# Transformer block with latent attention and a routed expert feed-forward layer

A Trainium2 kernel in raw Bass, and a series of changes to it. Each change is traced through the code, then its result is given.

Each of the five engines runs its own instruction stream, and semaphores placed by hand are all that orders them. The PE loop over `n` interleaves row-maximum scores (`nat`), transposed scores (`scores`), value sums (`weigh`) and the projection tasks (`pre_task`, `post_task`) of neighbouring batches. In that loop the tasks share the PSUM bank `misc`: PE raises `misc_filled` once per task, the reader on ScalarE or VectorE raises `misc_free` once, and the next task waits for that count. SyncE moves the bf16 splits of queries and keys through DRAM into the double-buffered `qst` and `kst`, while `keep_clock` issues a spare matmul into `misc` when the last task lies at least three passes back. VectorE then sorts the router scores into masks, and the feed-forward loop runs over 64 tiles with `bank`, `stp` and `obank`.

## The inputs

The reference program's inputs, by name, type and shape:

~~~text
L0_attn_x: float32 [4, 512, 128]
L0_attn_Wd_q_w: float32 [128, 64]
L0_attn_Wd_q_b: float32 [64]
L0_attn_Wu_q_w: float32 [64, 128]
L0_attn_Wu_q_b: float32 [128]
L0_attn_Wq_r_w: float32 [64, 128]
L0_attn_Wq_r_b: float32 [128]
L0_attn_Wk_r_w: float32 [128, 128]
L0_attn_Wk_r_b: float32 [128]
L0_attn_Wd_kv_w: float32 [128, 64]
L0_attn_Wd_kv_b: float32 [64]
L0_attn_Wu_k_w: float32 [64, 128]
L0_attn_Wu_k_b: float32 [128]
L0_attn_Wu_v_w: float32 [64, 128]
L0_attn_Wu_v_b: float32 [128]
L0_attn_Wo_w: float32 [128, 128]
L0_attn_Wo_b: float32 [128]
L0_ffn_Wr: float32 [128, 64]
L0_ffn_br: float32 [64]
L0_ffn_Wup: float32 [64, 128, 32]
L0_ffn_bup: float32 [64, 32]
L0_ffn_Wgate: float32 [64, 128, 32]
L0_ffn_bgate: float32 [64, 32]
L0_ffn_Wdown: float32 [64, 32, 128]
L0_ffn_bdown: float32 [64, 128]
~~~

## The kernel

This version passes the check below. Parts that the changes do not touch are left out, as marked.

~~~python
from contextlib import ExitStack
import concourse.bass as bass
from concourse import mybir
F32 = mybir.dt.float32
BF16 = mybir.dt.bfloat16
I32 = mybir.dt.int32
ALU = mybir.AluOpType
ACT = mybir.ActivationFunctionType
AX = mybir.AxisListType.X
P = 128
B, S, D = 4, 512, 128
NT = S // P
H, HD = 16, 8
LAT = 64
E, HE = 64, 32
GRP, TOPK = 64, 16
TOK = B * S
BUDGET = TOK // GRP * TOPK
HALF = TOK // 2
NB = HALF // GRP
RUN = S // 2
NE = E * HE // P
EPT = P // HE
SCALE = 1.0 / float(H + LAT + LAT) ** 0.5
EPS = 1e-5
QROWS = 48
MROWS = 2
KST = QROWS + MROWS
NPRE, NPOST = 9, 7
NQ = 4
UQ = 2 * NT
NQUAD = B * NQ
ST_LAG = 28
PV_LAG = 5
PT = 8
SORT = [(m, d) for m in (2 ** k for k in range(1, 11)) for d in [0] + [m >> j for j in range(2, 11) if m >> j]]
STAGES_RUN = sum(m <= 256 for m, _ in SORT)
STAGES_PAIR = sum(m <= 512 for m, _ in SORT)
SLOTS = 16 * NQUAD + ST_LAG + 2 * PV_LAG + 2
EARLY = 3 * NE
EARLY_FIRST, EARLY_DIGIT, EARLY_COUNT = 30, 1, 2
DIRECT = 5
DIGITS = 8
WD, WKR, WKRS, WR, WO = 0, 128, 256, 384, 448
WUQ, WQR, WQRS = 0, 128, 256
WUK, WUV = 0, 128
CBD, CCQ, CAQ, CBQ, CCK, CAK, CBK, CUP, CGT = 0, 1, 2, 3, 4, 5, 6, 7, 23
KID, KCOS, KSIN = 0, 128, 640
KTRI, KBLK, KH01, KPAIR, KOTHER, KNEXT, KONE = 0, 128, 256, 384, 512, 640, 768
KEND = 896
def pre_base(b):
    return b * NPRE + max(b - 2, 0) * NPOST
def post_base(b):
    return min(b + 3, B) * NPRE + b * NPOST
def pre_slot(b, k):
    return 64 * (b - 1) + 8 + 3 * k if b else k - NPRE
POST_AT = [34, 37, 40, 43, 51, 54, 61]
def post_slot(b, k):
    return 64 * (b + 1) + POST_AT[k]
def nat_use(n):
    return n + max(0, (n + 12) // 16 - 1)
def mt_use(g):
    return min(16 * (g + 1) + 4, 16 * NQUAD) + g
def build(nc, x, wa, wb, cols, rows, wup, wgate, wdown, bdown, trig, cst, selc, kdig, out):
    ctx = ExitStack()
    with ctx:
        def sb(name, shape, dt=F32):
            return ctx.enter_context(nc.sbuf_tensor(name, shape, dt))
        def sem(name):
            return ctx.enter_context(nc.semaphore(name))
        parts_dram = nc.dram_tensor("parts_dram", (B, 2, 2, 3 * 8, 8 * S), BF16, kind="Internal").ap()
# ... lines 72 to 141 left out
        def tiles(flat, first, count):
            return [flat[:, S * k:S * k + S] for k in range(first, first + count)]
# ... lines 144 to 153 left out
        bank = [ctx.enter_context(nc.psum_tensor(f"bank{i}", [P, 512], F32)) for i in range(2)]
        stp = ctx.enter_context(nc.psum_tensor("stp", [P, 2, 2, S], F32))
        obank = ctx.enter_context(nc.psum_tensor("obank", [P, S], F32))
        misc = ctx.enter_context(nc.psum_tensor("misc", [P, 512], F32))
# ... lines 158 to 204 left out
        pool_step = sem("pool_step")
        def pre_bank(b, k):
            if b:
                return misc[:, :]
            return (misc[:, :], bank[0][:, :], bank[1][:, :], stp[:, 0, 0], stp[:, 0, 1], stp[:, 1, 0],
                    stp[:, 1, 1], obank[:, :], misc[:, :])[k]
        block = ctx.enter_context(nc.Block())
        def h2(q, g1):
            return 4 * (q // 2) + 2 * g1 + q % 2
        @block.sync
        def _(sp):
            sp.dma_start(xin[:, 0], x[0].rearrange("(p i) d -> p i d", i=NT)).then_inc(loaded_x[0], 16)
            for dst, src in ((trig_s[:, KCOS:], trig[:, KCOS:]), (rows_s[:, :], rows[0].partition_broadcast(P))):
                sp.dma_start(dst, src).then_inc(loaded_w, 16)
            for b in range(1, B):
                sp.dma_start(xin[:, b], x[b].rearrange("(p i) d -> p i d", i=NT)).then_inc(loaded_x[b], 16)
            for dst, src in ((wup_s[:, :], wup), (wgate_s[:, :], wgate),
                             (wdown_s[:, :, :], wdown.rearrange("p (n d) -> p n d", n=NE)),
                             (bdown_s[:, :], bdown), (selc_s[0:96, :], selc), (cst_s[:, :], cst),
                             (kdig_s[:, :, :], kdig.rearrange("p (s k) -> p s k", k=16))):
                sp.dma_start(dst, src).then_inc(loaded_ffn, 16)
            def stack(b):
                for a in range(2):
                    sp.wait_ge(parts_ready, 2 * b + a + 1)
                    for hp in range(2):
                        sp.dma_start(parts_dram[b, a, hp].rearrange("(c d) (h t) -> (d h) c t", c=3, h=8),
                                     parts[64 * hp:64 * hp + 64, a]).then_inc(parts_stored[b], 16)
                    sp.wait_ge(parts_stored[b], 32 * (a + 1))
                    if b < 2:
                        sp.wait_ge(vzero, 1)
                    if b >= 2 and a == 0:
                        sp.wait_ge(st_filled, 32 * (b - 1))
                    for hp in range(2):
                        for r0, reps in ((0, 3), (24, 2), (40, 1)):
                            r = 64 * hp + r0
                            if a == 0:
                                sp.dma_start(qst[r:r + 8 * reps, b % 2],
                                             parts_dram[b, 0, hp, 0:8 * reps].rearrange("r (h t) -> r h t", h=8))\
                                  .then_inc(stacks_ready[b % 2], 16)
                            else:
                                part = 3 - reps
                                src = parts_dram[b, 1, hp, 8 * part:8 * part + 8]
                                sp.dma_start(kst[r:r + 8 * reps, b % 2],
                                             src.unsqueeze(0).broadcast_to([reps, 8, 8 * S]))\
                                  .then_inc(stacks_ready[b % 2], 16)
            def mrows(g):
                b, q = divmod(g, NQ)
                sp.wait_ge(nat_free, mt_use(g) + 1)
                for p in range(MROWS):
                    for hp in range(2):
                        a = h2(q, 0)
                        r, m = 64 * hp + QROWS + p, 4 * p + 2 * hp
                        sp.dma_start(qst[r:r + 1, b % 2, a:a + 3:2, :], mts[m:m + 2, g % 2, :])\
                          .then_inc(mrows_ready[g % 2], 16)
            stack(0)
            for b in range(B):
                for q in range(NQ):
                    if q == 2 and b + 1 < B:
                        stack(b + 1)
                    mrows(NQ * b + q)
            sp.wait_ge(swap_in, 1)
            for k in range(2):
                sp.dma_start(other[64 * k:64 * k + 64, :], ping[0][64 - 64 * k:128 - 64 * k, :]).then_inc(swapped, 16)
            sp.wait_ge(fsp_ready, 1)
            for half in range(2):
                tok = msf.rearrange("e (b h t) -> e b h t", b=B, h=2)[:, :, half]
                sp.dma_start(tok, ping[0][64 * half:64 * half + 64, :].rearrange("e (b t) -> e b t", b=B))\
                  .then_inc(fs_ready, 16)
            for part in range(3):
                if part:
                    sp.wait_ge(fsp_ready, 1 + part)
                for half in range(2):
                    for eg in range(2):
                        r = 64 * half + 32 * eg
                        tok = fs[32 * part:32 * part + 32, eg].rearrange("e (b h t) -> e b h t", b=B, h=2)[:, :, half]
                        sp.dma_start(tok, fsp[r:r + 32, part].rearrange("e (b t) -> e b t", b=B)).then_inc(fs_ready, 16)
            for blk in range(B):
                sp.wait_ge(y_ready, blk + 1)
                sp.dma_start(out[blk].rearrange("(p i) d -> p i d", i=NT), y_s[:, blk % 2])\
                  .then_inc(stored[blk % 2], 16)
            for k in range(2):
                sp.wait_ge(stored[k], 16 * B // 2)
        @block.gpsimd
        def _(pool):
            steps = [0]
            def link(ins):
                steps[0] += 1
                ins.then_inc(pool_step, 1)
                pool.wait_ge(pool_step, steps[0])
            def rsqrt(k):
                pool.wait_ge(var_ready, k + 1)
                pool.tensor_tensor(rstd[:, :], vare[:, :], half_neg[:, :], ALU.pow).then_inc(rstd_ready, 1)
            link(pool.memset(half_neg[:, :], -0.5))
            rsqrt(0)
            pool.wait_ge(loaded_w, 96)
            pool.tensor_copy(identb[:, :], ident).then_inc(consts_ready, 1)
            pool.memset(vaug[:, :, :, :, :], 0.0).then_inc(pool_step, 1)
            steps[0] += 1
            pool.memset(kst[:, :, :, :], 1.0).then_inc(vzero, 1)
            pool.wait_ge(pool_step, steps[0])
            v = vaug[:, :, :, :, :].rearrange("p a k (f j) c -> p (a k f) j c", j=2)
            for j in range(2):
                pool.memset(v[:, :, j, 16 * j + 8:16 * j + 9], 1.0).then_inc(vzero, 1)
            def split(b):
                for a in range(2):
                    pool.wait_ge(misc_free, pre_base(b) + 5 + 3 * a)
                    link(pool.tensor_tensor(rope[:, a, 2], rope[:, a, 2], rope[:, a, 1], ALU.add))
                    pool.wait_ge(parts_stored[b - 1], 64)
                    link(pool.tensor_copy(parts[:, a, 0], rope[:, a, 2]))
                    link(pool.tensor_tensor(rope[:, a, 1], rope[:, a, 2], parts[:, a, 0], ALU.subtract))
                    link(pool.tensor_copy(parts[:, a, 1], rope[:, a, 1]))
                    pool.tensor_tensor(parts[:, a, 2], rope[:, a, 1], parts[:, a, 1], ALU.subtract)\
                        .then_inc(parts_ready, 1)
            def residual(b):
                pool.wait_ge(loaded_x[b], 16)
                if b:
                    pool.wait_ge(misc_free, post_base(b - 1) + 4)
                pool.tensor_tensor(xbo[:, :, :], xin[:, b],
                                   rows_s[:, 128:256].unsqueeze(1).broadcast_to([P, NT, P]), ALU.add)\
                    .then_inc(xbo_ready, 1)
            k = 1
            for b in range(B + 2):
                if b < B:
                    if b:
                        rsqrt(k)
                        k += 1
                        split(b)
                if b == 0:
                    residual(0)
                if 2 <= b:
                    rsqrt(k)
                    k += 1
                    if b - 1 < B:
                        residual(b - 1)
            pool.wait_ge(loaded_ffn, 112)
            pool.tensor_copy(sel_s[:, :], selc_s[0:96, :]).then_inc(consts_ready, 1)
            pool.wait_ge(pv_done, NT * NQUAD)
            pool.wait_ge(parts_stored[B - 1], 64)
            pool.wait_ge(misc_free, post_base(B - 1) + NPOST)
            for t in range(EARLY):
                pool.wait_ge(silu_done, t + 1)
                pool.wait_ge(gate_out, t + 1)
                pool.tensor_tensor(early_u[t], act_s[:, t % 2], u_s[:, t % 2], ALU.mult).then_inc(early_done, 1)
        @block.scalar
        def _(act):
            def pre_task(b, k):
                base = pre_base(b) + k + 1
                if k == 0:
                    act.wait_ge(misc_filled, base)
                    if b:
                        act.wait_ge(misc_free, base - 1)
                    nc.scalar.activation(xnT[:, :].rearrange("d (p i) -> d i p", i=NT),
                                         pre_bank(b, k).rearrange("d (i p) -> d i p", i=NT), ACT.Copy)\
                        .then_inc(misc_free, 1)
                if k == 1:
                    act.wait_ge(misc_filled, base)
                    nc.scalar.activation(ctT[:, :], pre_bank(b, k), ACT.Identity, bias=cols_s[:, CBD:CBD + 1])\
                        .then_inc(misc_free, 1)
            def post_task(b, k):
                base = post_base(b) + k + 1
                if k == 2:
                    act.wait_ge(misc_filled, base)
                    nc.scalar.activation(otT[:, :, :], misc[:, :], ACT.Copy).then_inc(misc_free, 1)
                if k == 4:
                    act.wait_ge(misc_filled, base)
                    nc.scalar.activation(x2T[:, S * b:S * b + S].rearrange("d (p i) -> d i p", i=NT),
                                         misc[:, :].rearrange("d (i p) -> d i p", i=NT), ACT.Copy)\
                        .then_inc(misc_free, 1)
                if k == 6:
                    act.wait_ge(misc_filled, base)
                    nc.scalar.activation(scT[:, RUN * b:RUN * b + RUN], misc[:, 0:RUN], ACT.Copy)\
                        .then_inc(misc_free, 1)
            def router_exp(b):
                act.wait_ge(logits_ready, b + 1)
                nc.scalar.activation(sc[:, :, :], sc[:, :, :], ACT.Exp).then_inc(rexp_ready, 1)
            def ffn_out(blk):
                act.wait_ge(down_done, NE * (blk + 1))
                if blk:
                    act.wait_ge(yt_filled, blk)
                nc.scalar.activation(yT, obank[:, :], ACT.Copy).then_inc(yT_ready, 1)
            for dst, src in ((trig_s[:, 0:KCOS], trig[:, 0:KCOS]), (wa_s[:, :], wa), (cols_s[:, :], cols), (wb_s[:, :], wb)):
                act.dma_start(dst, src).then_inc(loaded_w, 16)
            act.wait_ge(loaded_w, 96)
            for k in range(2):
                pre_task(0, k)
            for n in range(SLOTS + 64):
# ... lines 391 to 397 left out
                if (n - ST_LAG) % 2 == 0 and u % UQ == 2 and (u // UQ) % 2 == 0 and 0 < u // UQ <= NQUAD:
# ... lines 399 to 401 left out
                    if g >= NQ:
                        act.wait_ge(misc_filled, post_base(g // NQ - 1) + s + 1)
                    nc.scalar.activation(osb[:, s], obank[:, :], ACT.Copy).then_inc(o_out, 1)
                for b in range(1, B):
                    for k in range(2):
# ... lines 407 to 414 left out
            act.wait_ge(loaded_ffn, 112)
            act.wait_ge(pv_done, NT * NQUAD)
            for t in range(B * NE):
                n = t % NE
# ... lines 419 to 423 left out
                nc.scalar.activation(act_s[:, t % 2], bank[t % 2][:, :], ACT.Silu,
                                     bias=cols_s[:, CUP + n:CUP + n + 1]).then_inc(silu_done, 1)
                if t < EARLY:
                    act.wait_ge(gate_filled, t + 1)
                    nc.scalar.activation(u_s[:, t % 2], stp[:, 0, t % 2], ACT.Identity,
                                         bias=cols_s[:, CGT + n:CGT + n + 1]).then_inc(gate_out, 1)
                if t == EARLY - 1:
                    for blk in range(EARLY // NE - 1):
# ... lines 432 to 436 left out
        def _(pe):
            def tile_w(c):
                return wa_s[:, c:c + P]
            def pre_task(b, k):
                base = pre_base(b) + k
                if b:
                    pe.wait_ge(misc_free, base)
                elif k:
                    pe.wait_ge(misc_free, min(k, 2))
                if k == 0:
                    pe.wait_ge(xn_ready, b + 1)
                    for i in range(NT):
                        last = nc.tensor.transpose(pre_bank(b, k)[:, P * i:P * i + P], xn[:, i], ident)
                elif k == 1:
                    last = nc.tensor.matmul(pre_bank(b, k), tile_w(WD), xnT[:, :], start=True, stop=True)
                elif k in (2, 3, 4):
                    c = (WQR, WQRS, WUQ)[k - 2]
                    last = nc.tensor.matmul(pre_bank(b, k), wb_s[0:64, c:c + P], ctT[0:64, :], start=True, stop=True)
                elif k in (5, 6):
                    last = nc.tensor.matmul(pre_bank(b, k), tile_w((WKR, WKRS)[k - 5]), xnT[:, :], start=True, stop=True)
                elif k == 7:
                    last = nc.tensor.matmul(pre_bank(b, k), wb_s[64:128, WUK:WUK + P], ctT[64:128, :],
                                            start=True, stop=True)
                else:
                    for i in range(NT):
                        last = nc.tensor.matmul(pre_bank(b, k)[:, P * i:P * i + P], ctT[64:128, P * i:P * i + P],
                                                wb_s[64:128, WUV:WUV + P], start=True, stop=True)
                last.then_inc(misc_filled, 1)
            def post_task(b, k):
                pe.wait_ge(misc_free, post_base(b) + k)
                if k in (0, 1):
                    pe.wait_ge(o_out, 2 * b + k + 1)
                    for i in range(NT):
                        last = nc.tensor.transpose(misc[:, P * i:P * i + P], osb[:, k, i::NT], ident)
                elif k == 2:
                    for i in range(NT):
                        last = nc.tensor.transpose(misc[:, P * i:P * i + P], ot[:, i], ident)
                elif k == 3:
                    for i in range(NT):
                        last = nc.tensor.matmul(misc[:, P * i:P * i + P], otT[:, i], tile_w(WO), start=True, stop=True)
                elif k == 4:
                    pe.wait_ge(xn2_ready, b + 1)
                    for i in range(NT):
                        last = nc.tensor.transpose(misc[:, P * i:P * i + P], xn[:, i], ident)
                elif k == 5:
                    for i in range(NT):
                        c = S * b + P * i
                        last = nc.tensor.matmul(misc[:, E * i:E * i + E], x2T[:, c:c + P], wa_s[:, WR:WR + E],
                                                start=True, stop=True)
                else:
                    pe.wait_ge(sc_ready, b + 1)
                    for i in range(NT):
                        r, c = 64 * (i // 2), P * (i % 2)
                        last = nc.tensor.matmul(misc[r:r + 64, c:c + P], sc[:, i], ident, start=True, stop=True)
                last.then_inc(misc_filled, 1)
            def nat(n):
                g, i = divmod(n, 16)
                b, q = divmod(g, NQ)
                t, g1, hp = i // 4, i // 2 % 2, i % 2
                if i == 0 and q == 0:
                    pe.wait_ge(stacks_ready[b % 2], 16 * 12 * (b // 2 + 1))
                use = nat_use(n)
                if use >= 2:
                    pe.wait_ge(nat_free, use - 1)
                r, h = 64 * hp, h2(q, g1)
                nc.tensor.matmul(bank[use % 2][:, :], qst[r:r + QROWS, b % 2, h, P * t:P * t + P],
                                 kst[r:r + QROWS, b % 2, h, :], start=True, stop=True).then_inc(nat_filled, 1)
            def max_rows(g):
                use = mt_use(g)
                pe.wait_ge(nat_free, use - 1)
                pe.wait_ge(mparts_ready, g + 1)
                o = bank[use % 2][0:4 * MROWS, 0:S // 2].bitcast(BF16)
                for t in range(NT):
                    last = nc.tensor.transpose(o[:, P * t:P * t + P],
                                               mpart[:, g % 2, t].rearrange("p a b -> p (a b)"), identb[:, :])
                last.then_inc(nat_filled, 1)
            def scores(u):
                g, k = divmod(u, UQ)
                b, q = divmod(g, NQ)
                kt, g1 = divmod(k, 2)
                if k == 0:
                    pe.wait_ge(mrows_ready[g % 2], 16 * 2 * MROWS * (g // 2 + 1))
                if u >= 2:
                    pe.wait_ge(exp_done, u - 1)
                h = h2(q, g1)
                for hp in range(2):
                    r = 64 * hp
                    last = nc.tensor.matmul(stp[:, u % 2, hp], kst[r:r + KST, b % 2, h, P * kt:P * kt + P],
                                            qst[r:r + KST, b % 2, h, :], start=True, stop=True)
                last.then_inc(st_filled, 1)
            def weigh(v):
                g, kt = divmod(v, NT)
                b, q = divmod(g, NQ)
                j = q % 2
                pe.wait_ge(exp_done, 2 * v + 2)
                if kt == 0:
                    pe.wait_ge(misc_free, pre_base(b) + NPRE)
                if kt == 0 and j == 0 and g:
                    pe.wait_ge(o_out, g // 2)
                for hp in range(2):
                    for g1 in range(2):
                        c = 32 * (2 * hp + g1)
                        last = nc.tensor.matmul(obank[c:c + 32, :], vaug[:, b % 2, kt, 8 * hp + h2(q, g1)],
                                                pt[:, (2 * v + g1) % PT, hp], start=(j == 0 and kt == 0),
                                                stop=(j == 1 and kt == NT - 1), tile_position=(0, c))
                last.then_inc(pv_done, 1)
            pe.wait_ge(loaded_w, 96)
            for k in range(NPRE):
                pre_task(0, k)
            pe.wait_ge(consts_ready, 1)
            pe.wait_ge(vzero, 3)
            used = [NPRE, 0]
            def keep_clock(n):
                if n - used[1] >= 3 and n < 16 * NQUAD:
                    pe.wait_ge(misc_free, used[0])
                    for k in range(1):
                        nc.tensor.matmul(misc[:, 0:512], identb[:, :], identb[:, :].unsqueeze(1).broadcast_to([P, 512 // P, P]),
                                         start=True, stop=True)
            for n in range(SLOTS + 64):
                keep_clock(n)
                if n < 16 * NQUAD:
                    nat(n)
                if n >= 16 and n % 16 == 3 and n // 16 <= NQUAD:
                    max_rows(n // 16 - 1)
                if (n - ST_LAG) % 2 == 0 and n >= ST_LAG:
                    u = (n - ST_LAG) // 2
                    if u < UQ * NQUAD:
                        scores(u)
                    if u >= PV_LAG and (u - PV_LAG) % 4 == 0 and u - PV_LAG < UQ * NQUAD:
                        weigh((u - PV_LAG) // 2)
                        weigh((u - PV_LAG) // 2 + 1)
                for b in range(1, B):
                    for k in range(NPRE):
                        if n == pre_slot(b, k):
                            pre_task(b, k)
                            used[:] = used[0] + 1, n
                for b in range(B):
                    for k in range(NPOST):
                        if n == post_slot(b, k):
                            post_task(b, k)
                            used[:] = used[0] + 1, n
            pe.wait_ge(loaded_ffn, 112)
            def up_gate(t):
                blk, n = divmod(t, NE)
                xb = x2T[:, S * blk:S * blk + S]
                if t >= 2:
                    pe.wait_ge(silu_done, t - 1)
                nc.tensor.matmul(bank[t % 2][:, :], wup_s[:, P * n:P * n + P], xb, start=True, stop=True)\
                    .then_inc(up_filled, 1)
                if t >= 2:
                    pe.wait_ge(gate_out, min(t - 1, EARLY))
                if t >= EARLY + 2:
                    pe.wait_ge(u_done, t - 1 - EARLY)
                nc.tensor.matmul(stp[:, 0, t % 2], wgate_s[:, P * n:P * n + P], xb, start=True, stop=True)\
                    .then_inc(gate_filled, 1)
            for t in range(EARLY_FIRST):
                up_gate(t)
            def summed(k, jobs):
                pe.wait_ge(rmat_in, k + 1)
                for c, w, mat, rhs in jobs:
                    last = nc.tensor.matmul(misc[:, c:c + w], cst_s[:, mat:mat + P], rhs, start=True, stop=True)
                last.then_inc(rmat_out, 1)
# ... lines 599 to 605 left out
            pe.wait_ge(rmat_in, DIGITS + 2)
            nc.tensor.transpose(misc[0:1, 0:P], one[:, 4:5], ident).then_inc(rmat_out, 1)
            pe.wait_ge(rmat_in, DIGITS + 3)
            nc.tensor.transpose(misc[:, P:P + 1], trow[0:1, P:2 * P], ident[0:1, 0:1]).then_inc(rmat_out, 1)
            for k in range(EARLY_COUNT):
                up_gate(done + k)
            summed(DIGITS + 3, [(0, 2, KPAIR, one[:, 6:8]), (2, B, KOTHER, eqc[:, :]), (2 + B, B, KNEXT, eqc[:, :])])
            for t in range(done + EARLY_COUNT, EARLY):
                up_gate(t)
            pe.wait_ge(fsp_ready, 3)
            for k in range(B * NT):
                b, i = divmod(k, NT)
# ... lines 618 to 622 left out
            pe.wait_ge(loaded_ffn, 112)
            pe.wait_ge(consts_ready, 2)
            pe.wait_ge(gate_out, EARLY)
            def mask(t):
                blk, n = divmod(t, NE)
                if t >= 2:
                    pe.wait_ge(h_done, t - 1)
                if t == DIRECT:
                    pe.wait_ge(fs_ready, 16 * 14)
                if t < DIRECT:
                    for half in range(2):
                        r = 64 * half
                        for part in range(3):
                            last = nc.tensor.matmul(stp[:, 1 - half, t % 2, 0:RUN], sel_s[r:r + 32, P * n:P * n + P],
                                                    fsp[r:r + 32, part, RUN * blk:RUN * blk + RUN],
                                                    start=part == 0, stop=part == 2)
                else:
                    last = nc.tensor.matmul(stp[:, 1, t % 2], sel_s[:, P * (n % 8):P * (n % 8) + P],
                                            fs[:, n // 8, S * blk:S * blk + S], start=True, stop=True)
                last.then_inc(mask_filled, 1)
            def down(t):
                blk, n = divmod(t, NE)
                pe.wait_ge(h_done, t + 1)
                if n == 0 and blk:
                    pe.wait_ge(yT_ready, blk)
                if n == NE - 1:
                    nc.tensor.matmul(obank[:, :], bdown_s[:, :], msf[:, S * blk:S * blk + S], start=False, stop=False)
                nc.tensor.matmul(obank[:, :], wdown_s[:, n], h_s[:, t % 3], start=n == 0, stop=n == NE - 1)\
                    .then_inc(down_done, 1)
            def back(blk):
                pe.wait_ge(yT_ready, blk + 1)
                pe.wait_ge(y_ready, blk + 0) if blk else pe.wait_ge(den_done, 1)
                for i in range(NT):
                    last = nc.tensor.transpose(misc[:, P * i:P * i + P], vaug_f[:, 7, i::NT], ident)
                last.then_inc(yt_filled, 1)
            for t in range(B * NE):
                blk, n = divmod(t, NE)
                if t >= EARLY:
                    up_gate(t)
                mask(t)
                if t >= 2:
                    down(t - 2)
                if n == 5 and blk:
                    back(blk - 1)
            down(B * NE - 2)
            down(B * NE - 1)
            back(B - 1)
        @block.vector
        def _(dve):
            steps = [0]
            V = nc.vector
            def link(ins):
                steps[0] += 1
                ins.then_inc(dve_step, 1)
                dve.wait_ge(dve_step, steps[0])
            def norm_stats(src):
                for i in range(NT):
                    last = V.bn_stats(stats[:, i], src[:, i])
                link(last)
                for i in range(NT):
                    last = V.bn_aggr(mv[:, i], stats[:, i])
                link(last)
                V.tensor_scalar(vare[:, :], mv[:, :, 1], EPS, None, ALU.add).then_inc(var_ready, 1)
            def norm_apply(src, k):
                dve.wait_ge(rstd_ready, k + 1)
                for i in range(NT):
                    last = V.tensor_scalar(xn[:, i], src[:, i], mv[:, i, 0:1], rstd[:, i:i + 1],
                                           ALU.subtract, ALU.mult)
                return last
            first_norm, second_norm = (0, 1, 2, 4), (3, 5, 6, 7)
            def pre_stats(b):
                dve.wait_ge(loaded_x[b], 16)
                norm_stats(xin[:, b])
            def pre_norm(b):
                norm_apply(xin[:, b], first_norm[b]).then_inc(xn_ready, 1)
            def pre_task(b, k):
                dve.wait_ge(misc_filled, pre_base(b) + k + 1)
                if k in (2, 3, 5, 6):
                    a, c = divmod(k - 2, 3)
                    if b:
                        dve.wait_ge(parts_ready, 2 * (b - 1) + a + 1)
                    col = ((CAQ, CBQ), (CAK, CBK))[a][c]
                    V.scalar_tensor_tensor(out=rope[:, a, c], in0=pre_bank(b, k), scalar=cols_s[:, col:col + 1],
                                           in1=(cosT, sinT)[c], op0=ALU.add, op1=ALU.mult).then_inc(misc_free, 1)
                elif k in (4, 7):
                    a = (k - 4) // 3
                    col = (CCQ, CCK)[a]
                    dve.wait_ge(misc_free, pre_base(b) + k)
                    V.scalar_tensor_tensor(out=rope[:, a, 2], in0=pre_bank(b, k), scalar=cols_s[:, col:col + 1],
                                           in1=rope[:, a, 0], op0=ALU.add, op1=ALU.add).then_inc(misc_free, 1)
                elif k == 8:
                    dve.wait_ge(vzero, 3)
                    if b >= 2:
                        dve.wait_ge(pv_done, NT * NQ * (b - 1))
                    m = pre_bank(b, k).rearrange("p (k f j d) -> p (k f) j d", k=NT, j=2, d=HD)
                    bv = rows_s[:, 0:128].rearrange("p (f j d) -> p f j d", j=2, d=HD)
                    vv = vaug[:, b % 2].rearrange("p k (f j) c -> p k f j c", j=2)
                    mm = pre_bank(b, k).rearrange("p (k f j d) -> p k f j d", k=NT, j=2, d=HD)
                    for j in range(2):
                        last = V.tensor_tensor(vv[:, :, :, j, 16 * j:16 * j + HD], mm[:, :, :, j, :],
                                               bv[:, :, j, :].unsqueeze(1).broadcast_to([P, NT, H // 2, HD]), ALU.add)
                        if j == 0:
                            link(last)
                    last.then_inc(misc_free, 1)
            def split_first(a):
                link(V.tensor_tensor(rope[:, a, 2], rope[:, a, 2], rope[:, a, 1], ALU.add))
                link(V.tensor_copy(parts[:, a, 0], rope[:, a, 2]))
                link(V.tensor_tensor(rope[:, a, 1], rope[:, a, 2], parts[:, a, 0], ALU.subtract))
                link(V.tensor_copy(parts[:, a, 1], rope[:, a, 1]))
                V.tensor_tensor(parts[:, a, 2], rope[:, a, 1], parts[:, a, 1], ALU.subtract).then_inc(parts_ready, 1)
            def post_task(b, k):
                if k in (0, 1, 3, 5):
                    dve.wait_ge(misc_filled, post_base(b) + k + 1)
                if k in (0, 1):
                    m = misc[:, :].rearrange("p (r c) -> p r c", c=16)
                    link(V.reciprocal(rden[:, k], m[:, :, 8]))
                    V.tensor_tensor(ot[:, :, 64 * k:64 * k + 64].rearrange("p i (r d) -> p i r d", d=HD),
                                    misc[:, :].rearrange("p (i r c) -> p i r c", i=NT, c=16)[:, :, :, 0:HD],
                                    rden[:, k].rearrange("p (i r) -> p i r", i=NT)
                                    .unsqueeze(3).broadcast_to([P, NT, 8, HD]), ALU.mult).then_inc(misc_free, 1)
                elif k == 3:
                    dve.wait_ge(xbo_ready, b + 1)
                    V.tensor_tensor(x2[:, b], misc[:, :].rearrange("p (i d) -> p i d", d=P), xbo[:, :, :], ALU.add)\
                        .then_inc(misc_free, 1)
                    dve.wait_ge(misc_free, post_base(b) + k + 1)
                    norm_stats(x2[:, b])
                elif k == 5:
                    V.tensor_tensor(sc[:, :, :], misc[:, 0:NT * E].rearrange("p (i e) -> p i e", e=E),
                                    rows_s[:, 256:320].unsqueeze(1).broadcast_to([P, NT, E]), ALU.add)\
                        .then_inc(misc_free, 1)
                    dve.wait_ge(misc_free, post_base(b) + k + 1)
                    link(V.tensor_reduce(srow[:, 0], sc[:, :, :], AX, ALU.max))
                    V.tensor_tensor(sc[:, :, :], sc[:, :, :], srow[:, 0].unsqueeze(2).broadcast_to([P, NT, E]),
                                    ALU.subtract).then_inc(logits_ready, 1)
            def router_norm(b):
                dve.wait_ge(rexp_ready, b + 1)
                link(V.tensor_reduce(srow[:, 1], sc[:, :, :], AX, ALU.add))
                link(V.reciprocal(srow[:, 2], srow[:, 1]))
                V.tensor_tensor(sc[:, :, :], sc[:, :, :], srow[:, 2].unsqueeze(2).broadcast_to([P, NT, E]),
                                ALU.mult).then_inc(sc_ready, 1)
            def row_max(n):
                g, i = divmod(n, 16)
                t, c = i // 4, 2 * (i % 2) + i // 2 % 2
                use = nat_use(n)
                dve.wait_ge(nat_filled, use + 1)
                V.tensor_reduce(mx[:, g % 2, t, c:c + 1], bank[use % 2][:, :], AX, ALU.max).then_inc(nat_free, 1)
            def max_parts(g):
                dve.wait_ge(nat_free, nat_use(16 * g + 15) + 1)
                if g >= 2:
                    dve.wait_ge(nat_filled, mt_use(g - 2) + 1)
                m = mx[:, g % 2]
                link(V.tensor_scalar(mpart[:, g % 2, :, 0], m, -1.0, None, ALU.mult))
                V.scalar_tensor_tensor(out=mpart[:, g % 2, :, 1], in0=m, scalar=-1.0, in1=mpart[:, g % 2, :, 0],
                                       op0=ALU.mult, op1=ALU.subtract).then_inc(mparts_ready, 1)
            def max_rows(g):
                use = mt_use(g)
                dve.wait_ge(nat_filled, use + 1)
                if g >= 2:
                    dve.wait_ge(mrows_ready[g % 2], 32 * MROWS * (g // 2))
                V.tensor_copy(mts[:, g % 2, :], bank[use % 2][0:4 * MROWS, 0:S // 2].bitcast(BF16))\
                    .then_inc(nat_free, 1)
            def exchange(top_d, low_d, top_s, low_s):
                V.tensor_tensor(top_d, top_s, low_s, ALU.max)
                link(V.tensor_tensor(low_d, top_s, low_s, ALU.min))
# ... lines 787 to 799 left out
            def sort_b(b, ks):
                dve.wait_ge(misc_free, post_base(b) + NPOST)
                for k in ks:
                    sort_stage(k, RUN * b, RUN * b + RUN)
            def merge(b2, ks):
                for k in ks:
                    sort_stage(k, S * (b2 - 1), S * b2)
            pre_stats(0)
            pre_norm(0)
            dve.wait_ge(loaded_w, 96)
            for k in range(2, NPRE):
                pre_task(0, k)
                if k in (4, 7):
                    dve.wait_ge(misc_free, k + 1)
                    split_first(k // 7)
            for n in range(SLOTS + 64):
# ... lines 816 to 865 left out
            def ask():
                asks[0] += 1
                V.engine_nop().then_inc(rmat_in, 1)
                dve.wait_ge(rmat_out, asks[0])
# ... lines 870 to 918 left out
            link(V.tensor_copy(fsp[:, 0], ping[0][:, :]))
            V.engine_nop().then_inc(fsp_ready, 1)
            link(V.tensor_tensor(ping[1][:, :], ping[0][:, :], fsp[:, 0], ALU.subtract))
            link(V.tensor_copy(fsp[:, 1], ping[1][:, :]))
            V.engine_nop().then_inc(fsp_ready, 1)
            V.tensor_tensor(fsp[:, 2], ping[1][:, :], fsp[:, 1], ALU.subtract).then_inc(fsp_ready, 1)
            dve.wait_ge(den_done, 1)
            link(V.tensor_scalar(rtok[:, :], misc[:, 0:NT * B], 1e-6, None, ALU.add))
            link(V.reciprocal(rtok[:, :], rtok[:, :]))
            def finish(blk):
                dve.wait_ge(yt_filled, blk + 1)
                if blk >= 2:
                    dve.wait_ge(stored[blk % 2], 16 * (blk // 2))
                for i in range(NT):
                    k = NT * blk + i
                    last = V.scalar_tensor_tensor(out=y_s[:, blk % 2, i], in0=misc[:, P * i:P * i + P],
                                                  scalar=rtok[:, k:k + 1], in1=x2[:, blk, i],
                                                  op0=ALU.mult, op1=ALU.add)
                last.then_inc(y_ready, 1)
            for t in range(B * NE):
# ... lines 939 to 942 left out
                else:
# ... lines 944 to 946 left out
                    if t >= 2:
                        dve.wait_ge(h_done, t - 1)
                    V.scalar_tensor_tensor(out=u, in0=stp[:, 0, t % 2], scalar=cols_s[:, CGT + n:CGT + n + 1],
                                           in1=act_s[:, t % 2], op0=ALU.add, op1=ALU.mult).then_inc(u_done, 1)
                    dve.wait_ge(u_done, t + 1 - EARLY)
                dve.wait_ge(mask_filled, t + 1)
                if t >= 3:
                    dve.wait_ge(down_done, t - 2)
                if t < DIRECT:
                    for half in range(2):
                        c = RUN * half
                        last = V.tensor_tensor(h_s[:, t % 3, c:c + RUN], stp[:, 1 - half, t % 2, 0:RUN],
                                               u[:, c:c + RUN], ALU.mult)
                    last.then_inc(h_done, 1)
                else:
                    V.tensor_tensor(h_s[:, t % 3], stp[:, 1, t % 2], u, ALU.mult).then_inc(h_done, 1)
                if n == 6 and blk:
                    finish(blk - 1)
            finish(B - 1)
    return nc
def kernel(**inputs):
# ... lines 968 to 1015 left out
    args = [nc.dram_tensor(k, v.shape, mybir.dt.from_np(v.dtype), kind="ExternalInput").ap() for k, v in arrays.items()]
    out = nc.dram_tensor("out", (B, S, D), F32, kind="ExternalOutput").ap()
# ... lines 1018 to 1021 left out
~~~

## The check

Each version is built for the chip and then run in the instruction-level simulator with its race detector on. The run must end, and the outputs must be finite and agree with the reference within bounds. A version can fail by a data race (a PSUM bank conflict among them), a semaphore race, a deadlock, NaN or inf, wrong values, a read of memory that it has not written, or a refusal by the build. The simulator fills memory that was never written with NaN and refuses most reads of bytes that still belong to an earlier tile.

## Change 1, to the kernel above

This one passes the check and is taken as given; some later changes start from it.

~~~diff
--- before.py
+++ after.py
@@ -545,15 +545,7 @@
                 pre_task(0, k)
             pe.wait_ge(consts_ready, 1)
             pe.wait_ge(vzero, 3)
-            used = [NPRE, 0]
-            def keep_clock(n):
-                if n - used[1] >= 3 and n < 16 * NQUAD:
-                    pe.wait_ge(misc_free, used[0])
-                    for k in range(1):
-                        nc.tensor.matmul(misc[:, 0:512], identb[:, :], identb[:, :].unsqueeze(1).broadcast_to([P, 512 // P, P]),
-                                         start=True, stop=True)
             for n in range(SLOTS + 64):
-                keep_clock(n)
                 if n < 16 * NQUAD:
                     nat(n)
                 if n >= 16 and n % 16 == 3 and n // 16 <= NQUAD:
@@ -562,19 +554,16 @@
                     u = (n - ST_LAG) // 2
                     if u < UQ * NQUAD:
                         scores(u)
-                    if u >= PV_LAG and (u - PV_LAG) % 4 == 0 and u - PV_LAG < UQ * NQUAD:
+                    if u >= PV_LAG and (u - PV_LAG) % 2 == 0 and u - PV_LAG < UQ * NQUAD:
                         weigh((u - PV_LAG) // 2)
-                        weigh((u - PV_LAG) // 2 + 1)
                 for b in range(1, B):
                     for k in range(NPRE):
                         if n == pre_slot(b, k):
                             pre_task(b, k)
-                            used[:] = used[0] + 1, n
                 for b in range(B):
                     for k in range(NPOST):
                         if n == post_slot(b, k):
                             post_task(b, k)
-                            used[:] = used[0] + 1, n
             pe.wait_ge(loaded_ffn, 112)
             def up_gate(t):
                 blk, n = divmod(t, NE)
~~~

## Change 2, to the kernel above

~~~diff
--- before.py
+++ after.py
@@ -549,8 +549,8 @@
             def keep_clock(n):
                 if n - used[1] >= 3 and n < 16 * NQUAD:
                     pe.wait_ge(misc_free, used[0])
-                    for k in range(1):
-                        nc.tensor.matmul(misc[:, 0:512], identb[:, :], identb[:, :].unsqueeze(1).broadcast_to([P, 512 // P, P]),
+                    for k in range(2):
+                        nc.tensor.matmul(misc[:, 0:512], kst[0:KST, 0, 0, 0:P], kst[0:KST, 0, 0, 0:512],
                                          start=True, stop=True)
             for n in range(SLOTS + 64):
                 keep_clock(n)
~~~

The change makes `keep_clock` issue two matmuls instead of one, each reading `kst` buffer 0 in place of `identb` and writing all 512 columns of `misc`. Two things are to be checked: whether both matmuls' reads of `kst` are ordered against the DMAs of `stack` that refill buffer 0, and whether one `misc_free` wait protects `misc` for both writes.

Both matmuls read `kst[0:KST, 0, 0, ...]`, head 0 of buffer 0. `stack(0)` fills it before `nat(0)` passes `stacks_ready[0]` 192, and the first `keep_clock` is at n = 3. `stack(2)` refills it behind `st_filled` 32, which counts `scores` alone. The reads from n = 101 up to `nat(128)` raise no semaphore, and no count that SyncE has waited for by then covers them, so they are unordered with that refill. This fault needs `parts_ready` 6, hence `pre_task(2, 7)` at n = 93, and something earlier breaks.

One `pe.wait_ge(misc_free, used[0])` stands before the first matmul; the second follows it on PE's queue, and both stationary operands start at partition 0. Results already in `misc` are therefore read. What follows is the other side. At n = 29, `used[0]` is 9 + 7 = 16, and `pre_task(1, 7)` in that pass waits for `misc_free` 16 too, a count reached before the spare matmuls began. Its stationary `wb_s[64:128, WUK:WUK + P]` starts at partition 64.

Two row tiles then write one bank across all partitions, which the Trainium skill's page "PSUM — Partial Sum Buffer" leaves to software to synchronize. The waits between the second spare matmul and the task, on `nat_free` in `nat(29)` and on `misc_free` 16, do not cover that matmul: `misc` races.

Verdict: it fails with a data race.

Result: the version failed with a data race.

~~~text
PsumBankConflict: PSUM bank conflict (core 0): PE WRITE(misc) and the earlier PE WRITE(misc) both use PSUM bank 7, partitions 0-31, and nothing orders them: the earlier instruction is PE instruction #86 and engine PE is only synchronized with PE instructions through #81. PSUM collision: two Tensor Engine matmuls from different row tiles (stationary operands at SBUF partitions 0 and 64, tiling mode 64x128) write the same PSUM bank quadrant (partitions 0-127 and 0-127) without ordering. The PE array runs different row tiles of one tiling mode concurrently; on trn2 this is NRT error 1004 (PSUM_COLLISION) at 4 or more fp32 columns per matmul and silently wrong sums at 1-2 columns. Order the two with a semaphore wait, or put them on different banks. (neuron-cc's scheduler fences such pairs, in a pass concourse does not run; Tile serializes the accesses to each PSUM bank.)
[cut]
~~~

## Change 3, to the kernel above

~~~diff
--- before.py
+++ after.py
@@ -265,15 +265,12 @@
             sp.wait_ge(swap_in, 1)
             for k in range(2):
                 sp.dma_start(other[64 * k:64 * k + 64, :], ping[0][64 - 64 * k:128 - 64 * k, :]).then_inc(swapped, 16)
-            sp.wait_ge(fsp_ready, 1)
+            sp.wait_ge(fsp_ready, 3)
             for half in range(2):
                 tok = msf.rearrange("e (b h t) -> e b h t", b=B, h=2)[:, :, half]
                 sp.dma_start(tok, ping[0][64 * half:64 * half + 64, :].rearrange("e (b t) -> e b t", b=B))\
                   .then_inc(fs_ready, 16)
-            for part in range(3):
-                if part:
-                    sp.wait_ge(fsp_ready, 1 + part)
-                for half in range(2):
+                for part in range(3):
                     for eg in range(2):
                         r = 64 * half + 32 * eg
                         tok = fs[32 * part:32 * part + 32, eg].rearrange("e (b h t) -> e b h t", b=B, h=2)[:, :, half]
@@ -296,8 +293,6 @@
                 pool.tensor_tensor(rstd[:, :], vare[:, :], half_neg[:, :], ALU.pow).then_inc(rstd_ready, 1)
             link(pool.memset(half_neg[:, :], -0.5))
             rsqrt(0)
-            pool.wait_ge(loaded_w, 96)
-            pool.tensor_copy(identb[:, :], ident).then_inc(consts_ready, 1)
             pool.memset(vaug[:, :, :, :, :], 0.0).then_inc(pool_step, 1)
             steps[0] += 1
             pool.memset(kst[:, :, :, :], 1.0).then_inc(vzero, 1)
@@ -305,6 +300,8 @@
             v = vaug[:, :, :, :, :].rearrange("p a k (f j) c -> p (a k f) j c", j=2)
             for j in range(2):
                 pool.memset(v[:, :, j, 16 * j + 8:16 * j + 9], 1.0).then_inc(vzero, 1)
+            pool.wait_ge(loaded_w, 96)
+            pool.tensor_copy(identb[:, :], ident).then_inc(consts_ready, 1)
             def split(b):
                 for a in range(2):
                     pool.wait_ge(misc_free, pre_base(b) + 5 + 3 * a)
~~~

The change makes SyncE wait for all of `fsp_ready` before copying `msf` and `fs`, nests the part loop inside the half loop, and moves Pool's `identb` copy after the memsets. Two things are to be checked: whether the reordered DMAs cover all of `fs` and bring `fs_ready` to the count `mask` awaits, and whether `identb` and the `vzero` memsets are complete before their first readers.

Per half the loops issue one copy into `msf` and 3 × 2 copies into `fs`: 2 × 7 = 14 DMAs, covering every (half, part, eg) once, so `fs_ready` reaches 224, the `16 * 14` that `mask` awaits at `t == DIRECT`. VectorE raises `fsp_ready` three times with only its own `link` waits between, so the count 3 needs none of these DMAs. In those lines it writes `ping[1]` and `fsp`, leaving `ping[0]` for the copy. `mask` reads `fsp` for t below 5 and `fs` from t = 5; in the printed lines `msf` is first read in `down(15)`, issued at t = 17, behind the same wait.

Pool's memsets need no loaded data. `vzero` still gets one increment from `kst` and two from `vaug`. `loaded_w` 96 is six DMAs, two from SyncE and four from ScalarE, issued without waiting on Pool, so the later copy into `identb` still runs. PE waits for `consts_ready` 1 and `vzero` 3 before its loop; `keep_clock` first reads `identb` at n = 3. `stack(0)` waits for `vzero` 1, and VectorE's task 8 waits for 3. Every first reader stays behind its writer.

Verdict: it passes the check.

Result: the version passed the check.

## Change 4, on top of change 1

~~~diff
--- before.py
+++ after.py
@@ -265,15 +265,12 @@
             sp.wait_ge(swap_in, 1)
             for k in range(2):
                 sp.dma_start(other[64 * k:64 * k + 64, :], ping[0][64 - 64 * k:128 - 64 * k, :]).then_inc(swapped, 16)
-            sp.wait_ge(fsp_ready, 1)
+            sp.wait_ge(fsp_ready, 3)
             for half in range(2):
                 tok = msf.rearrange("e (b h t) -> e b h t", b=B, h=2)[:, :, half]
                 sp.dma_start(tok, ping[0][64 * half:64 * half + 64, :].rearrange("e (b t) -> e b t", b=B))\
                   .then_inc(fs_ready, 16)
-            for part in range(3):
-                if part:
-                    sp.wait_ge(fsp_ready, 1 + part)
-                for half in range(2):
+                for part in range(3):
                     for eg in range(2):
                         r = 64 * half + 32 * eg
                         tok = fs[32 * part:32 * part + 32, eg].rearrange("e (b h t) -> e b h t", b=B, h=2)[:, :, half]
@@ -296,8 +293,6 @@
                 pool.tensor_tensor(rstd[:, :], vare[:, :], half_neg[:, :], ALU.pow).then_inc(rstd_ready, 1)
             link(pool.memset(half_neg[:, :], -0.5))
             rsqrt(0)
-            pool.wait_ge(loaded_w, 96)
-            pool.tensor_copy(identb[:, :], ident).then_inc(consts_ready, 1)
             pool.memset(vaug[:, :, :, :, :], 0.0).then_inc(pool_step, 1)
             steps[0] += 1
             pool.memset(kst[:, :, :, :], 1.0).then_inc(vzero, 1)
@@ -305,6 +300,8 @@
             v = vaug[:, :, :, :, :].rearrange("p a k (f j) c -> p (a k f) j c", j=2)
             for j in range(2):
                 pool.memset(v[:, :, j, 16 * j + 8:16 * j + 9], 1.0).then_inc(vzero, 1)
+            pool.wait_ge(loaded_w, 96)
+            pool.tensor_copy(identb[:, :], ident).then_inc(consts_ready, 1)
             def split(b):
                 for a in range(2):
                     pool.wait_ge(misc_free, pre_base(b) + 5 + 3 * a)
~~~

The change delays the `msf` and `fs` copies until `fsp_ready` reaches 3, puts the part loop inside the half loop, and moves Pool's `identb` copy behind the `vaug` and `kst` memsets. Two things are to be checked: whether the fourteen DMAs still fill `msf` and `fs` and match the `fs_ready` wait, and whether `consts_ready` and `vzero` still cover `identb`, `vaug` and `kst` before their first uses.

Each half issues one copy of `ping[0]` into `msf`, then three parts times two `eg` into `fs`. The source rows `64 * half + 32 * eg` and the targets `fs[32 * part:32 * part + 32, eg]` meet every combination once: 14 DMAs and 224 on `fs_ready`. PE's wait at `t == DIRECT` asks for `16 * 14` = 224. Before t = 5 `mask` reads `fsp`, guarded by PE's own `fsp_ready` 3. VectorE goes from 1 to that 3 through `link` waits alone, so SyncE's longer wait is met. In the printed lines `msf` is first read by `down(15)` at t = 17.

On Pool the `kst` memset gives `vzero` one and the two `vaug` memsets give two, with no wait on `loaded_w` ahead of them. `stack(0)` waits for `vzero` 1 before its DMAs into `kst`, and `nat(0)` waits for those through `stacks_ready[0]` 192. VectorE's task 8 waits for `vzero` 3 before writing `vaug`. The copy into `identb` then waits for six load DMAs, none of which waits on Pool. PE holds at `consts_ready` 1 ahead of its loop, and `max_rows(0)` at n = 19 is the first reader of `identb`. Every use stays covered.

Verdict: it passes the check.

Result: the version passed the check.

## Change 5, on top of change 1

~~~diff
--- before.py
+++ after.py
@@ -494,7 +494,7 @@
                 b, q = divmod(g, NQ)
                 t, g1, hp = i // 4, i // 2 % 2, i % 2
                 if i == 0 and q == 0:
-                    pe.wait_ge(stacks_ready[b % 2], 16 * 12 * (b // 2 + 1))
+                    pe.wait_ge(stacks_ready[b % 2], 16 * 18 * (b // 2 + 1))
                 use = nat_use(n)
                 if use >= 2:
                     pe.wait_ge(nat_free, use - 1)
@@ -541,9 +541,9 @@
                                                 stop=(j == 1 and kt == NT - 1), tile_position=(0, c))
                 last.then_inc(pv_done, 1)
             pe.wait_ge(loaded_w, 96)
+            pe.wait_ge(consts_ready, 1)
             for k in range(NPRE):
                 pre_task(0, k)
-            pe.wait_ge(consts_ready, 1)
             pe.wait_ge(vzero, 3)
             for n in range(SLOTS + 64):
                 if n < 16 * NQUAD:
@@ -554,8 +554,9 @@
                     u = (n - ST_LAG) // 2
                     if u < UQ * NQUAD:
                         scores(u)
-                    if u >= PV_LAG and (u - PV_LAG) % 2 == 0 and u - PV_LAG < UQ * NQUAD:
+                    if u >= PV_LAG and (u - PV_LAG) % 4 == 0 and u - PV_LAG < UQ * NQUAD:
                         weigh((u - PV_LAG) // 2)
+                        weigh((u - PV_LAG) // 2 + 1)
                 for b in range(1, B):
                     for k in range(NPRE):
                         if n == pre_slot(b, k):
~~~

The change raises the `stacks_ready` threshold in `nat` from 12 to 18 DMAs per stack, moves PE's `consts_ready` wait before the first `pre_task` calls, and issues `weigh` in pairs. Two things are to be checked: whether the increments `stack` has made by each `nat` wait reach the new threshold, and whether Pool can signal `consts_ready` without any result of PE's `pre_task`.

For each `a`, `stack` issues 2 × 3 DMAs that raise `stacks_ready[b % 2]`: 12 per call, 192 counts. Buffer 0 gets 192 from `stack(0)` and its next 192 only from `stack(2)`. `nat(0)` has b = 0 and now asks for 16 × 18 = 288, so it holds at 192.

Pool raises `consts_ready` after `rsqrt(0)`, which needs `var_ready` 1 from VectorE's `pre_stats(0)`, and after `loaded_w` 96, which DMAs raise. No result of PE's `pre_task` enters, so the moved wait passes and PE does arrive at `nat(0)`. The paired `weigh` calls begin at u = 5, n = 38, and are not reached.

SyncE runs `stack(0)` and then `mrows(0)`, which waits for `nat_free` `mt_use(0) + 1` = 21. `nat_free` is raised by VectorE in `row_max` and `max_rows`, each behind `nat_filled`; `row_max(0)` needs `nat_filled` 1, which `nat(0)` raises. `stack(2)` stands in SyncE's pass b = 1, q = 2, behind `mrows(0)`. PE waits for SyncE, SyncE for VectorE, and VectorE for PE: the circle is closed and the run cannot end.

Verdict: it deadlocks.

Result: the version deadlocked.

~~~text
DeadlockException: Deadlock detected!
simulate(): machine quiescent with 37 timeline(s) still parked — deadlock:
  core 0 I-1313: parked on DeviceAcquire { device: Engine { engine: PE, component: WAIT_STAGE }, role: OTHER, parts: DeviceParts { mask: 65535, mode: 0 } }
  core 0 I-1313: parked on SemWait { wait: SyncWait { sync_type: semaphore, id: 118, ant_name: Some("stacks_ready0"), wait_mode: sem_ge_imm, wait_value: Some(288), wait_reg: None }, receive_overhead_ns: 29 }
  core 0 I-1314: parked on DeviceAcquire { device: Engine { engine: PE, component: WAIT_STAGE }, role: OTHER, parts: DeviceParts { mask: 65535, mode: 0 } }
  core 0 I-1316: parked on DeviceAcquire { device: Engine { engine: PE, component: WAIT_STAGE }, role: OTHER, parts: DeviceParts { mask: 65535, mode: 0 } }
[cut]
~~~
